# A change to a kernel

A Trainium2 kernel in Tile for eight cores. Each change is traced through the code before it is run; then its result is given, and at the end why.

## The inputs

From the reference program:

~~~python
kernel_name = 'mk_seq_preln_d1_jaxref_r2_18dd4c'
_drawn_inputs = setup_float32
def setup_float32(seed: int=0):
    np.random.seed(seed)
    _w = jnp.asarray
    def _L0_attn_setup():
        import jax, jax.numpy as jnp
        import numpy as np
        N_HEADS = 16
        WINDOW = 128
        def _sliding_window_bias(seq_len: int) -> jnp.ndarray:
            i = jnp.arange(seq_len)[:, None]
            j = jnp.arange(seq_len)[None, :]
            allowed = jnp.abs(i - j) <= WINDOW
            return jnp.where(allowed, 0.0, -jnp.inf).astype(jnp.float32)
        key = jax.random.key(0)
        ks = jax.random.split(key, 6)
        B, S, D = (2, 1024, 512)
        std = 0.02
        x = jax.random.normal(ks[0], (B, S, D), dtype=jnp.float32)
        wq = jax.random.normal(ks[1], (D, D), dtype=jnp.float32) * std
        wk = jax.random.normal(ks[2], (D, D), dtype=jnp.float32) * std
        wv = jax.random.normal(ks[3], (D, D), dtype=jnp.float32) * std
        wo = jax.random.normal(ks[4], (D, D), dtype=jnp.float32) * std
        bq = jnp.zeros((D,), jnp.float32)
        bk = jnp.zeros((D,), jnp.float32)
        bv = jnp.zeros((D,), jnp.float32)
        bo = jnp.zeros((D,), jnp.float32)
        return {'x': x, 'wq': wq, 'bq': bq, 'wk': wk, 'bk': bk, 'wv': wv, 'bv': bv, 'wo': wo, 'bo': bo}
    _L0_attn_in = _L0_attn_setup()
    def _L0_ffn_setup():
        import jax, jax.numpy as jnp
        import numpy as np
        IN_FEATURES = 512
        OUT_FEATURES = 512
        B, S = (8, 2048)
        key = jax.random.key(0)
        kx, kw = jax.random.split(key)
        x = jax.random.normal(kx, (B, S, IN_FEATURES), dtype=jnp.float32)
        weight = jax.random.normal(kw, (OUT_FEATURES, IN_FEATURES), dtype=jnp.float32) * 0.1
        bias = jnp.zeros((OUT_FEATURES,), dtype=jnp.float32)
        return {'x': x, 'weight': weight, 'bias': bias}
    _L0_ffn_in = _L0_ffn_setup()
    _d = {'L0_attn_x': _L0_attn_in['x'], 'L0_attn_wq': _L0_attn_in['wq'], 'L0_attn_bq': _L0_attn_in['bq'], 'L0_attn_wk': _L0_attn_in['wk'], 'L0_attn_bk': _L0_attn_in['bk'], 'L0_attn_wv': _L0_attn_in['wv'], 'L0_attn_bv': _L0_attn_in['bv'], 'L0_attn_wo': _L0_attn_in['wo'], 'L0_attn_bo': _L0_attn_in['bo'], 'L0_ffn_weight': _L0_ffn_in['weight'], 'L0_ffn_bias': _L0_ffn_in['bias']}
    _x0 = _d['L0_attn_x']
    _d['L0_attn_x'] = jax.random.normal(jax.random.fold_in(jax.random.key(0), 1), (4, 2048, 512), dtype=_x0.dtype)
    del _x0
    return _d
def setup_float32(seed=0):
    import zlib
    import numpy as np
    out = dict(_drawn_inputs(seed))
    spreads = {'L0_attn_bq': (0.0, 0.8),
     'L0_attn_bk': (0.0, 0.8),
     'L0_attn_bv': (0.0, 0.1),
     'L0_attn_bo': (0.0, 0.1),
     'L0_ffn_bias': (0.0, 0.1)}
    factors = {'L0_attn_wq': 7.621, 'L0_attn_wk': 7.45, 'L0_attn_wv': 3.438}
    for name, (base, spread) in spreads.items():
        noise = np.random.default_rng([zlib.crc32(name.encode()), seed]).standard_normal(out[name].shape)
        drawn = base * np.exp(spread * noise) if base else spread * noise
        out[name] = jnp.asarray(drawn.astype(out[name].dtype))
    for name, factor in factors.items():
        out[name] = (out[name] * factor).astype(out[name].dtype)
    return out
def setup_inputs():
    return {k: jnp.asarray(v).astype(jnp.bfloat16) for k, v in setup_float32(0).items()}
~~~

## The kernel

This version passes the check below.

~~~python
from concourse import bass, mybir
from concourse.libnrt import (
    PhysicalAddress,
    get_dma_mask_from_physical,
    logical_to_physical_core_id,
)
ET = mybir.EngineType
AF = mybir.ActivationFunctionType
OP = mybir.AluOpType
AX = mybir.AxisListType
BF = mybir.dt.bfloat16
F16 = mybir.dt.float16
F32 = mybir.dt.float32
NB = 8
NK = 9
H = 16
SCALE = 32 ** -0.5
GAMMA = 0.5 * 3.63 * 32 ** 0.5
R_MIN, R_MAX = 1e-36, 1e32
L_MIN = 1e-37
MAGIC = 1536.0
GROUP = [list(range(8))]
def input_shard_spec():
    return {"L0_attn_x": (("core_a", "core_b"), None, None)}
def row_view(ap_1d, n=128):
    return ap_1d.unsqueeze(0).partition_broadcast(n) if ap_1d.ndim == 1 else ap_1d
def kernel(tc, ins, outs):
    nc = tc.nc
    out = outs[0]
    x = ins["L0_attn_x"]
    with (
        tc.sbuf_pool(name="cst", bufs=1) as cst,
        tc.sbuf_pool(name="wk", bufs=2) as wk,
        tc.psum_pool(name="ps", bufs=1) as ps,
    ):
        ha = nc.scalar.partition_id() % 2
        hs = nc.sync.partition_id() % 2
        xt = cst.tile([128, NK, 512], BF, name="xt")
        def load_x(i, eng):
            off = (ha if eng is nc.scalar else hs) * (1920 - 256 * i) + 128 * i
            eng.dma_start(out=xt[:, i, :], in_=x[0, bass.ds(off, 128), :])
        wT = {}
        def load_w(n, eng):
            wT[n] = cst.tile([128, 4, 512], BF, name="T" + n)
            eng.dma_start_transpose(out=wT[n][:], in_=ins[n][:, :])
        brow = cst.tile([1, 2, 512], BF, name="brow")
        bv = cst.tile([128, 512], BF, name="bv")
        bo = cst.tile([128, 512], BF, name="bo")
        fb = cst.tile([128, 512], BF, name="fb")
        nc.gpsimd.dma_start(out=brow[:, 0, :], in_=ins["L0_attn_bq"][:].unsqueeze(0))
        nc.gpsimd.dma_start(out=brow[:, 1, :], in_=ins["L0_attn_bk"][:].unsqueeze(0))
        ones = cst.tile([128, 128], BF, name="ones")
        nc.gpsimd.memset(ones[:], 1.0)
        ident = cst.tile([128, 128], BF, name="ident")
        nc.gpsimd.affine_select(out=ident[:], in_=ones[:], pattern=[[-1, 128]], compare_op=OP.is_equal, fill=0.0, base=0, channel_multiplier=1)
        still = cst.tile([128, 512], BF, name="still")
        nc.vector.memset(still[:], 0.0)
        cb = cst.tile([128, 2], F32, name="cb")
        nc.vector.memset(cb[:, 0:1], 1e-5)
        nc.vector.memset(cb[:, 1:2], 1e-12)
        magic = cst.tile([128, 1], F32, name="magic")
        nc.vector.memset(magic[:], MAGIC)
        AB = cst.tile([128, 3, 128], BF, name="AB")
        for k, s in enumerate((1, -1, 1)):
            nc.gpsimd.affine_select(out=AB[:, k, :], in_=ones[:], pattern=[[-s, 128]], compare_op=OP.is_ge, fill=0.0, base=0, channel_multiplier=s)
        BD = cst.tile([128, 4, 4, 32], BF, name="BD")
        SEL = cst.tile([128, 4, 128], BF, name="SEL")
        nc.vector.memset(BD[:], 0.0)
        for g in range(4):
            for j in range(4):
                nc.gpsimd.memset(BD[32 * j:32 * j + 32, g, j, g:g + 1], 1.0)
        selc = cst.tile([128, 4], BF, name="selc")
        msk = cst.tile([128, 2, 128], BF, name="msk")
        gh = nc.gpsimd.partition_id() % 2
        nc.gpsimd.tensor_copy(msk[:], AB[:, bass.ds(gh, 2), :])
        nc.gpsimd.dma_start(out=bv[:], in_=ins["L0_attn_bv"][:].partition_broadcast(128))
        nc.gpsimd.dma_start(out=bo[:], in_=ins["L0_attn_bo"][:].partition_broadcast(128))
        nc.gpsimd.dma_start(out=fb[:], in_=ins["L0_ffn_bias"][:].partition_broadcast(128))
        bcol = cst.tile([128, 8], F32, name="bcol")
        xnT = cst.tile([128, NK, 4, 128], BF, name="xnT")
        QT = cst.tile([128, NB, 4, 128], BF, name="QT")
        KT = cst.tile([128, NK, 4, 128], BF, name="KT")
        V1 = cst.tile([128, NK, H, 33], BF, name="V1")
        nc.gpsimd.memset(V1[:, :, :, 32:33], 1.0)
        CT = cst.tile([128, NB, 128], BF, name="CT")
        R = cst.tile([128, NB, H], F32, name="R")
        x1 = cst.tile([128, NB, 512], F32, name="x1")
        zb = cst.tile([128, NB, 512], BF, name="zb")
        zm = cst.tile([128, NB + 1], F32, name="zm")
        safe = cst.tile([128, NB, H], F32, name="safe")
        cr = cst.tile([128, 512], F32, name="cr")
        bvc = cst.tile([128, 4], BF, name="bvc")
        tr = cst.tile([128, 4, 512], F16, name="tr")
        rsum = cst.tile([128, 512], F16, name="rsum")
        o12 = cst.tile([128, 128], F16, name="o12")
        onesf = cst.tile([128, 128], F32, name="onesf")
        identf = cst.tile([128, 2, 128], F32, name="identf")
        wsc = cst.tile([128, 3], F32, name="wsc")
        def mm_tile(tag="mm"):
            return ps.tile([128, 512], F32, name=tag, bufs=1)
        def pair(dtype=F32, shape=(2, 512)):
            return ps.tile([128, *shape], dtype, name="S", bufs=3)
        def bias_columns():
            p = mm_tile("pv")
            for t in range(2):
                for c in range(4):
                    nc.tensor.matmul(p[:, 4 * t + c:4 * t + c + 1], lhsT=brow[:, t, 128 * c:128 * c + 128], rhs=ones[0:1, 0:1], start=True, stop=True)
            nc.vector.tensor_copy(bcol[:], p[:, 0:8])
        mvs, rss, mvt = {}, {}, {}
        def stats(key, src, t=None, k=0):
            st = wk.tile([128, 6], F32, name=key[0] + "st", bufs=4)
            nc.vector.bn_stats(st[:], src)
            if t is None or t not in mvt:
                mvt[t] = wk.tile([128, 2, 2], F32, name="mv", bufs=6)
            mv = mvt[t][:, k, :]
            nc.vector.bn_aggr(mv, st[:])
            mvs[key] = mv
        def rstd(*keys, t=None):
            rs = wk.tile([128, 2], F32, name="rs", bufs=6)
            lo, hi = (0, 2) if len(keys) == 2 else (1, 2) if t is not None and keys[0][0] == "a" else (0, 1)
            nc.scalar.activation(rs[:, lo:hi], mvt[t][:, lo:hi, 1], AF.Ln, bias=cb[:, 0:1])
            nc.scalar.activation(rs[:, lo:hi], rs[:, lo:hi], AF.Exp, scale=-0.5)
            for k, key in zip(range(lo, hi), keys):
                rss[key] = rs[:, k:k + 1]
        def norm1(b, pe=False):
            xn = wk.tile([128, 512], BF, name="xn", bufs=3)
            nc.vector.tensor_scalar(xn[:], xt[:, b, :], mvs["a", b][:, 0:1], rss["a", b], OP.subtract, OP.mult)
            if not pe:
                nc.sync.dma_start_transpose(out=xnT[:, b], in_=xn[:])
            return xn
        def pe_transpose(dst, src, copy, tag="mm"):
            p = ps.tile([128, 4, 128], BF, name=tag, bufs=1)
            for k in range(4):
                nc.tensor.transpose(p[:, k, :], src[:, 128 * k:128 * k + 128], ident[:])
            copy(dst, p[:])
        def vcopy(d, s):
            nc.vector.tensor_copy(d, s)
        def acopy(d, s):
            nc.scalar.activation(d, s, AF.Copy)
        pj = {}
        def proj_mm(key, w, b, p=None):
            p = mm_tile() if p is None else p
            for c in range(4):
                for k in range(4):
                    nc.tensor.matmul(p[:, 128 * c:128 * c + 128], lhsT=w[:, k, 128 * c:128 * c + 128], rhs=xnT[:, b, k, :], start=(k == 0), stop=(k == 3))
            pj[key] = p
        def evict(key, dst, col, b):
            nc.vector.tensor_tensor(dst[:, b], pj.pop(key)[:].rearrange("p (c t) -> p c t", c=4), bcol[:, col:col + 4].unsqueeze(2).broadcast_to([128, 4, 128]), OP.add)
        def proj(dst, w, col, b, p=None):
            proj_mm("p", w, b, p)
            evict("p", dst, col, b)
        sqs = {}
        def square(b, eng):
            sq = wk.tile([128, 4, 128], BF, name="sq", bufs=2)
            if eng == "act":
                nc.scalar.activation(sq[:], QT[:, b], AF.Square)
            else:
                nc.vector.tensor_tensor(sq[:], QT[:, b], QT[:, b], OP.mult)
            sqs[b] = sq
        def free_half(i, hf):
            return pvs[i, hf][:, 4:8, :].rearrange("p h d -> p (h d)")
        def qnorm(b, p):
            for g in range(4):
                nc.tensor.matmul(p[:, 0:128], lhsT=BD[:, g].rearrange("p a b -> p (a b)"), rhs=sqs[b][:, g, :], start=(g == 0), stop=(g == 3))
            n2 = wk.tile([128, 128], F32, name="n2", bufs=2)
            nc.scalar.activation(n2[:], p[:, 0:128], AF.Ln, bias=cb[:, 1:2], scale=GAMMA * GAMMA)
            nc.scalar.activation(CT[:, b, :], n2[:], AF.Exp, scale=0.5)
        def v_proj(b, tag="mm", eng=None):
            p = mm_tile(tag)
            for k in range(4):
                nc.tensor.matmul(p[:], lhsT=xnT[:, b, k, :], rhs=wT["L0_attn_wv"][:, k, :], start=(k == 0), stop=(k == 3))
            src = p[:].rearrange("p (h d) -> p h d", d=32)
            if eng is None:
                nc.scalar.activation(V1[:, b, :, 0:32], src, AF.Copy)
            else:
                eng.tensor_copy(V1[:, b, :, 0:32], src)
        def residual_bias():
            p = mm_tile()
            for c in range(4):
                nc.tensor.matmul(p[:, c:c + 1], lhsT=bv[0:1, 128 * c:128 * c + 128], rhs=ones[0:1, 0:1], start=True, stop=True)
            nc.vector.tensor_copy(bvc[:], p[:, 0:4])
        def residual_row():
            p = mm_tile()
            for k in range(4):
                nc.tensor.matmul(p[:], lhsT=bvc[:, k:k + 1].broadcast_to([128, 128]), rhs=wT["L0_attn_wo"][:, k, :], start=(k == 0), stop=(k == 3))
            nc.vector.tensor_tensor(cr[:], p[:], bo[:], OP.add)
        def resid(i):
            nc.gpsimd.tensor_tensor(x1[:, i, :], xt[:, i, :], cr[:], OP.add)
        Ps, os_, oTs, pvs = {}, {}, {}, {}
        def pieces(i):
            return [i] + ([i - 1] if i else []) + [i + 1]
        def scores(i, g, between=None):
            kbs = pieces(i)
            n = 128 * len(kbs)
            Sp = [pair(), pair()]
            S = [Sp[j // 2][:, j % 2, :] for j in range(4)]
            for j in range(4):
                r = slice(32 * j, 32 * j + 32)
                nc.tensor.matmul(S[j][:, :n].rearrange("p (t q) -> p t q", q=128), lhsT=SEL[r, g, :], rhs=CT[r, i, :].unsqueeze(1).broadcast_to([32, len(kbs), 128]), start=True, stop=False)
            for t, kb in enumerate(kbs):
                for j in range(4):
                    r = slice(32 * j, 32 * j + 32)
                    nc.tensor.matmul(S[j][:, 128 * t:128 * t + 128], lhsT=KT[r, kb, g, :], rhs=QT[r, i, g, :], start=False, stop=(t == len(kbs) - 1))
            P = wk.tile([128, 4, 384], BF, name="P", bufs=3)
            for k in range(2):
                nc.scalar.activation(P[:, 2 * k:2 * k + 2, :n], Sp[k][:, :, :n], AF.Exp, scale=SCALE)
                if k == 0 and between:
                    between()
            Ps[i, g] = P
        def mask(i, g, jj, eng):
            kbs = pieces(i)
            n = 128 * len(kbs)
            m = msk[:] if i else msk[:, 1:2, :]
            e = Ps[i, g][:, jj:jj + 2, 128:n].rearrange("p j (t q) -> p j t q", q=128)
            eng.tensor_tensor(e, e, m.unsqueeze(1).broadcast_to([128, 2, len(kbs) - 1, 128]), OP.mult)
        def values(i, g):
            kbs = pieces(i)
            P = Ps.pop((i, g))
            if g % 2 == 0:
                pvs[i, g // 2] = ps.tile([128, 8, 33], F32, name="pv", bufs=1)
            pv = pvs[i, g // 2]
            for j in range(4):
                for t, kb in enumerate(kbs):
                    nc.tensor.matmul(pv[:, 4 * (g % 2) + j, :], lhsT=P[:, j, 128 * t:128 * t + 128], rhs=V1[:, kb, 4 * g + j, :], start=(t == 0), stop=(t == len(kbs) - 1))
        def outputs(i, hf, dma=True):
            pv = pvs.pop((i, hf))
            if hf == 0:
                os_[i] = wk.tile([128, 512], BF, name="o", bufs=2)
            h0 = 8 * hf
            nc.vector.tensor_scalar(R[:, i, h0:h0 + 8], pv[:, :, 32], L_MIN, None, OP.max)
            nc.vector.reciprocal(R[:, i, h0:h0 + 8], R[:, i, h0:h0 + 8])
            nc.vector.tensor_tensor(os_[i][:, 32 * h0:32 * h0 + 256].rearrange("p (h d) -> p h d", d=32), pv[:, :, 0:32], R[:, i, h0:h0 + 8].unsqueeze(2).broadcast_to([128, 8, 32]), OP.mult)
            if hf:
                if dma and i < NB - 2:
                    oTs[i] = wk.tile([128, 4, 128], BF, name="oT", bufs=2)
                    nc.sync.dma_start_transpose(out=oTs[i][:], in_=os_[i][:])
        def check_rows(lo, hi):
            nc.vector.tensor_scalar(safe[:, lo:hi], R[:, lo:hi], R_MAX, None, OP.is_le)
            nc.vector.scalar_tensor_tensor(safe[:, lo:hi], R[:, lo:hi], R_MIN, safe[:, lo:hi], OP.is_ge, OP.mult)
        def oT_half(i, hf, eng):
            if i not in oTs:
                oTs[i] = wk.tile([128, 4, 128], BF, name="oT", bufs=2)
            p = mm_tile()[:, 0:128].bitcast(BF).rearrange("p (k t) -> p k t", k=2)
            for k in range(2):
                c = 256 * hf + 128 * k
                nc.tensor.transpose(p[:, k, :], os_[i][:, c:c + 128], ident[:])
            eng.tensor_copy(oTs[i][:, 2 * hf:2 * hf + 2, :], p)
        def wo_half(i, p, hf, more=False):
            for k in (2 * hf, 2 * hf + 1):
                nc.tensor.matmul(p[:], lhsT=oTs[i][:, k, :], rhs=wT["L0_attn_wo"][:, k, :], start=(k == 0 and not more), stop=(k == 3))
        def warm_up(n, tag="pv", w=None):
            w = mm_tile(tag)[:] if w is None else w
            for _ in range(n):
                nc.tensor.matmul(w, lhsT=still[:, 0:128], rhs=still[:, 0:w.shape[-1]], start=True, stop=True)
        def ffn_bias(i):
            nc.gpsimd.tensor_tensor(x1[:, i, :], x1[:, i, :], fb[:], OP.add)
        def wo(i):
            p = mm_tile()
            for k in range(4):
                nc.tensor.matmul(p[:], lhsT=oTs[i][:, k, :], rhs=wT["L0_attn_wo"][:, k, :], start=(k == 0), stop=(k == 3))
            nc.vector.tensor_tensor(x1[:, i, :], p[:], x1[:, i, :], OP.add)
        def norm2(i, p=None):
            src = x1[:, i, :] if p is None else p[:]
            nc.vector.tensor_scalar(zb[:, i, :], src, mvs["b", i][:, 0:1], rss["b", i], OP.subtract, OP.mult)
        def absmax(i):
            nc.vector.tensor_reduce(zm[:, i:i + 1], zb[:, i, :], AX.X, OP.max, apply_absolute_value=True)
        every = cst.tile([128, 8, NB + 1], F32, name="every")
        zTs = {}
        def z_tile():
            for k in range(2):
                zTs[k] = pair(BF, (4, 4, 128))
        def zslot(i):
            return {0: 0, 3: 1, 1: 2, 2: 3}.get(i, i)
        def zT(i):
            return zTs[zslot(i) // 4][:, zslot(i) % 4]
        def z_transpose(i):
            for k in range(4):
                nc.tensor.transpose(zT(i)[:, k, :], zb[:, i, 128 * k:128 * k + 128], ident[:])
        fp = {}
        fps = {}
        def cols(i):
            return [slice(0, 512)] if i else [slice(0, 256), slice(256, 512)]
        parts = [(i, c) for i in range(NB) for c in cols(i)]
        def correct(n):
            i, c = parts[n]
            fp[n] = mm_tile(("mm", "pv")[n % 3]) if n % 3 < 2 else fps[0][:, 0, :]
            nc.tensor.matmul(fp[n][:, c], lhsT=o12[:], rhs=rsum[:, c], start=True, stop=False)
        ws = cst.tile([128, 4], F32, name="ws")
        wsum = cst.tile([128, 1], F32, name="wsum")
        oh = cst.tile([128, 128], F16, name="oh")
        nc.gpsimd.memset(oh[:], 1.0)
        nc.gpsimd.memset(onesf[:], 1.0)
        nc.gpsimd.memset(o12[:], -MAGIC / 128)
        tn = cst.tile([128, 512], F16, name="tn")
        def tern_scale(k):
            nc.vector.tensor_reduce(ws[:, k:k + 1], wT["L0_ffn_weight"][:, k], AX.X, OP.add, apply_absolute_value=True)
        def tern_bcast(p):
            nc.tensor.matmul(p[:, 0:4], lhsT=onesf[:], rhs=ws[:], start=True, stop=True)
            nc.vector.tensor_reduce(wsum[:], p[:, 0:4], AX.X, OP.add)
            for k, f in enumerate((1.0, 0.5, -0.5)):
                nc.vector.tensor_scalar(wsc[:, k:k + 1], wsum[:], f / (512 * 512), None, OP.mult)
        def tern_quant(k):
            w = wT["L0_ffn_weight"][:, k]
            nc.vector.tensor_scalar(tn[:], w, wsc[:, 2:3], None, OP.is_lt)
            nc.vector.scalar_tensor_tensor(tr[:, k], w, wsc[:, 1:2], tn[:], OP.is_gt, OP.subtract)
        def tern_sum():
            p = mm_tile()
            for k in range(4):
                nc.tensor.matmul(p[:], lhsT=oh[:], rhs=tr[:, k, :], start=(k == 0), stop=(k == 3))
            nc.scalar.activation(rsum[:], p[:], AF.Copy)
        with tc.manual_schedule(engines={ET.PE, ET.Activation, ET.DVE, ET.Pool, ET.SP}):
            for n in ("wq", "wk", "wv"):
                load_w("L0_attn_" + n, nc.sync)
            load_x(0, nc.scalar)
            load_x(1, nc.scalar)
            nc.scalar.preload_act_table_set("natural_log_exp_and_others")
            load_x(2, nc.scalar)
            for i in range(3, NK):
                load_x(i, nc.sync)
            with nc.allow_low_precision(reason="0/1 sums are exact"):
                nc.vector.tensor_reduce(selc[:], ident[:].rearrange("p (j c) -> p c j", c=32)[:, 0:4, :], AX.X, OP.add)
            nc.vector.tensor_scalar(SEL[:], selc[:].unsqueeze(2).broadcast_to([128, 4, 128]), -1.0, None, OP.mult)
            nc.vector.tensor_scalar(identf[:, 0, :], ident[:], 1.0 / 127.0, None, OP.mult)
            nc.vector.tensor_copy(identf[:, 1, :], ident[:])
            warm_up(12)
            stats(("a", 0), xt[:, 0, :])
            rstd(("a", 0))
            stats(("a", 1), xt[:, 1, :])
            rstd(("a", 1))
            xn0 = norm1(0, pe=True)
            xn1 = norm1(1, pe=True)
            pe_transpose(xnT[:, 0], xn0, vcopy, "pv")
            pe_transpose(xnT[:, 1], xn1, acopy, "mm")
            bias_columns()
            stats(("a", 2), xt[:, 2, :])
            rstd(("a", 2))
            proj_mm("q", wT["L0_attn_wq"], 0, pair()[:, 0, :])
            proj_mm("k", wT["L0_attn_wk"], 0, pair()[:, 0, :])
            evict("q", QT, 0, 0)
            square(0, "dve")
            residual_bias()
            proj_mm("k1", wT["L0_attn_wk"], 1, pair()[:, 0, :])
            evict("k", KT, 4, 0)
            norm1(2)
            load_w("L0_attn_wo", nc.sync)
            load_w("L0_ffn_weight", nc.sync)
            qnorm(0, mm_tile())
            evict("k1", KT, 4, 1)
            v_proj(0, "pv", nc.vector)
            units = [(i, g) for i in range(NB) for g in range(4)]
            pending = []
            def flush():
                while pending:
                    outputs(*pending.pop())
            for u, (i, g) in enumerate(units):
                last = i == NB - 1
                scores(i, g, (lambda: qnorm(i + 1, free_half(i, 0))) if g == 2 and not last else None)
                if g == 1 and i >= 3:
                    ffn_bias(i - 3)
                if (i, g) == (1, 1):
                    resid(0)
                if i and g == (1 if last else 3):
                    resid(i)
                mask(i, g, 0, nc.gpsimd)
                if u:
                    mask(*units[u - 1], 2, nc.vector)
                flush()
                if u == 0:
                    stats(("a", 3), xt[:, 3, :])
                    rstd(("a", 3))
                if g == 0 and 1 <= i and i + 3 < NK:
                    norm1(i + 3)
                if (i, g) == (0, 1):
                    norm1(3)
                if g == 0 and 3 <= i < NB - 1:
                    norm2(i - 3)
                if g == 1 and 2 <= i < NB - 1:
                    stats(("b", i - 2), x1[:, i - 2, :], i, 0)
                if g == 1 and 3 <= i < NB - 1:
                    absmax(i - 3)
                if (i, g) == (6, 3):
                    norm2(4)
                if g == 2 and i + 4 < NK:
                    stats(("a", i + 4), xt[:, i + 4, :], i, 1)
                if g == (3 if i < 6 else 2) and i < NB - 1:
                    ks = ([("b", i - 2)] if i >= 2 else []) + ([("a", i + 4)] if i + 4 < NK else [])
                    rstd(*ks, t=i)
                if (i, g) in ((0, 3), (1, 0), (1, 1), (1, 3)):
                    tern_scale({(0, 3): 0, (1, 0): 1, (1, 1): 2, (1, 3): 3}[i, g])
                if (i, g) == (2, 0):
                    tern_bcast(free_half(1, 1))
                if last:
                    if g == 2:
                        wo(6)
                    if g < 2:
                        oT_half(6, g, nc.vector)
                    if g == 0:
                        warm_up(6, w=free_half(6, 1))
                if u == 0:
                    v_proj(1)
                    proj(QT, wT["L0_attn_wq"], 0, 1, mm_tile("pv"))
                if g == (1 if i == 0 else 0) and not last:
                    square(i + 1, "act")
                if g == 0 and 2 <= i < NB - 1:
                    wo(i - 2)
                if (i, g) == (1, 0):
                    residual_row()
                if g == 1 and i + 2 < NK:
                    v_proj(i + 2)
                if g == 2 and i + 2 < NK:
                    proj(KT, wT["L0_attn_wk"], 4, i + 2)
                if g == 3 and i + 2 < NB:
                    proj(QT, wT["L0_attn_wq"], 0, i + 2)
                if (i, g) == (6, 3):
                    wo(5)
                if u:
                    pi, pg = units[u - 1]
                    values(pi, pg)
                    if pg % 2:
                        pending.append((pi, pg // 2))
                if last:
                    flush()
                    if g == 0:
                        absmax(4)
                        stats(("b", 5), x1[:, 5, :])
                        rstd(("b", 5))
                    if g == 1:
                        norm2(5)
                        warm_up(8, w=free_half(7, 0))
                    if g == 2:
                        absmax(5)
                if (i, g) in ((2, 1), (3, 3), (4, 3), (5, 2)):
                    tern_quant(i - 2)
            mask(*units[-1], 2, nc.vector)
            stats(("b", NB - 2), x1[:, NB - 2, :])
            tern_sum()
            e = NB - 1
            rstd(("b", e - 1))
            oT_half(e, 0, nc.vector)
            pw = pair()[:, 0, :]
            values(e, 3)
            nc.tensor.matmul(pw[:], lhsT=identf[:, 1, :], rhs=x1[:, e, :], start=True, stop=False)
            outputs(e, 1)
            z_tile()
            norm2(e - 1)
            oT_half(e, 1, nc.vector)
            nc.vector.memset(every[:], 0.0)
            absmax(e - 1)
            wo_half(e, pw, 0, True)
            wo_half(e, pw, 1, True)
            for i in range(4):
                z_transpose(i)
            stats(("b", e), pw[:])
            rstd(("b", e))
            check_rows(0, NB)
            nc.vector.tensor_reduce(zm[:, NB:], safe[:], AX.XY, OP.min)
            norm2(e, pw)
            absmax(e)
            nc.scalar.activation(x1[:, e, :], pw[:], AF.Copy)
            ffn_bias(e - 2)
            ffn_bias(e - 1)
            ffn_bias(e)
            for i in range(4, NB - 1):
                z_transpose(i)
            warm_up(4, "mm")
            z_transpose(e)
            correct(0)
            correct(1)
        recv = cst.tile([128, NB, 7, 512], BF, name="recv")
        m8 = cst.tile([128, 1], F32, name="m8")
        ok8 = cst.tile([128, 1], F32, name="ok8")
        okn = cst.tile([1, 1], mybir.dt.int32, name="okn")
        isc = cst.tile([128, 3], F32, name="isc")
        fin = cst.tile([128, NB, 512], BF, name="fin")
        def feed_forward():
            fps[0] = pair()
            with tc.collective(replica_groups=GROUP, shared_outs=[every[:], recv[:]], sems=10) as cc:
                inc = cc.remote_dma_broadcast_einops(every[:], zm[:], remote_sem=cc.sems[9], repeat="R p f -> S p R f")
                cc.wait_inc(cc.sems[9], inc, acquire=[every[:]])
                nc.vector.tensor_reduce(m8[:], every[:, :, 0:NB], AX.XY, OP.max)
                p = fps[0][:, 1, 0:128]
                nc.tensor.matmul(p, lhsT=m8[:].broadcast_to([128, 128]), rhs=identf[:, 0, :], start=True, stop=True)
                nc.vector.tensor_reduce(isc[:, 0:1], p, AX.X, OP.max)
                nc.vector.reciprocal(isc[:, 1:2], isc[:, 0:1])
                with tc.manual_schedule(engines={ET.PE, ET.Activation, ET.DVE}):
                    warm_up(4, w=fps[0][:, 1, :])
                    qs = {}
                    def scaled(i):
                        qs[i] = wk.tile([128, 512], F16, name="q", bufs=4)
                        z = zT(i).rearrange("p k t -> p (k t)")
                        if i == 0:
                            nc.vector.tensor_scalar(qs[i][:], z, isc[:, 1:2], MAGIC, OP.mult, OP.add)
                        else:
                            nc.scalar.activation(qs[i][:], z, AF.Identity, scale=isc[:, 1:2], bias=magic[:])
                    def clamp(i):
                        nc.vector.tensor_scalar(qs[i][:], qs[i][:], MAGIC + 127.0, MAGIC - 128.0, OP.min, OP.max)
                    def ffn(n):
                        i, c = parts[n]
                        for k in range(4):
                            nc.tensor.matmul(fp[n][:, c], lhsT=qs[i][:, 128 * k:128 * k + 128], rhs=tr[:, k, c], start=False, stop=(k == 3))
                    def finish(n):
                        i, c = parts[n]
                        nc.vector.scalar_tensor_tensor(fin[:, i, c], fp[n][:, c], isc[:, 2:3], x1[:, i, c], OP.mult, OP.add)
                    for i in range(3):
                        scaled(i)
                    clamp(0)
                    nc.vector.tensor_tensor(isc[:, 2:3], isc[:, 0:1], wsc[:, 0:1], OP.mult)
                    clamp(1)
                    ffn(0)
                    ffn(1)
                    correct(2)
                    ffn(2)
                    finish(0)
                    correct(3)
                    for n in range(1, len(parts)):
                        finish(n)
                        if n + 1 < NB:
                            clamp(n + 1)
                            ffn(n + 2)
                        if n + 2 < NB:
                            scaled(n + 2)
                            correct(n + 3)
                    nc.vector.tensor_reduce(ok8[:], every[:, :, NB:], AX.XY, OP.min)
                    p = mm_tile("pv")
                    nc.tensor.matmul(p[:, 0:1], lhsT=onesf[:], rhs=ok8[:], start=True, stop=True)
                    nc.vector.tensor_copy(okn[:], p[0:1, 0:1])
                for arm in tc.SwitchCoreId([ET.Pool, ET.SP], n=128):
                    rank = arm.logical % 8
                    base = arm.logical - rank
                    root = logical_to_physical_core_id(base, arm.node_id_4)
                    pa = PhysicalAddress.from_phys(root, node_id=arm.node_id_4)
                    if rank:
                        mask = get_dma_mask_from_physical(int(arm) % 128, root)
                        slot = 4 * (rank % 2) + rank // 2 - 1
                        for n, (i, c) in enumerate(parts):
                            cc.remote_dma(recv[:, i, slot, c], fin[:, i, c], remote_sem=cc.sems[n], pid=pa.pnc, routing_id=pa.rid, dma_engine_mask=mask)
                    else:
                        inc = sum(
                            get_dma_mask_from_physical(logical_to_physical_core_id(base + r, arm.node_id_4), root).bit_count()
                            for r in range(1, 8)
                        )
                        for n, (i, c) in enumerate(parts):
                            lo = slice(128 * i, 128 * i + 128)
                            hi = slice(1920 - 128 * i, 2048 - 128 * i)
                            nc.gpsimd.dma_start(out=out[0, lo, c], in_=fin[:, i, c])
                            cc.wait_inc(cc.sems[n], inc, acquire=[recv[:, i, :, c]])
                            nc.sync.dma_start(out=out[1:4, lo, c].rearrange("b p f -> p b f"), in_=recv[:, i, 0:3, c])
                            nc.sync.dma_start(out=out[0:4, hi, c].rearrange("b p f -> p b f"), in_=recv[:, i, 3:7, c])
        def attend_exact(i):
            kbs = pieces(i)
            n = 128 * len(kbs)
            MT = wk.tile([128, 4, 32], BF, name="MT", bufs=1)
            nc.vector.memset(MT[:], 0.0)
            for g in range(4):
                Sp = [pair(), pair()]
                for t, kb in enumerate(kbs):
                    for j in range(4):
                        r = slice(32 * j, 32 * j + 32)
                        nc.tensor.matmul(Sp[j // 2][:, j % 2, 128 * t:128 * t + 128], lhsT=QT[r, i, g, :], rhs=KT[r, kb, g, :], start=True, stop=True)
                far = far2[:, 0 if i else 1:2, :].rearrange("p t k -> p (t k)")
                for k, S in enumerate(Sp):
                    nc.vector.tensor_tensor(S[:, :, 128:n], S[:, :, 128:n], far.unsqueeze(1).broadcast_to([128, 2, n - 128]), OP.add)
                    nc.vector.tensor_reduce(MT[:, 2 * k:2 * k + 2, g], S[:, :, 0:n], AX.X, OP.max)
            p = ps.tile([128, 128], BF, name="mm", bufs=1)
            nc.tensor.transpose(p[:], MT[:].rearrange("p j c -> p (j c)"), ident[:])
            nc.vector.tensor_copy(CT[:, i, :], p[:])
            for g in range(4):
                scores(i, g)
                m = msk[:, 0 if i else 1:2, :].rearrange("p t k -> p (t k)")
                for jj in (0, 2):
                    e = Ps[i, g][:, jj:jj + 2, 128:n]
                    nc.vector.scalar_tensor_tensor(e, e, 1e30, m.unsqueeze(1).broadcast_to([128, 2, n - 128]), OP.min, OP.mult)
                values(i, g)
                if g % 2:
                    outputs(i, g // 2, False)
            oTs.pop(i, None)
            oT_half(i, 0, nc.vector)
            oT_half(i, 1, nc.vector)
            nc.vector.tensor_tensor(x1[:, i, :], xt[:, i, :], cr[:], OP.add)
            wo(i)
            stats(("b", i), x1[:, i, :])
            rstd(("b", i))
            norm2(i)
            absmax(i)
            ffn_bias(i)
        feed_forward()
        n_ok = nc.values_load(okn[:], min_val=0, max_val=128)
        with tc.If(n_ok < 128):
            far2 = wk.tile([128, 2, 128], F32, name="far2", bufs=1)
            fh = 1 - nc.gpsimd.partition_id() % 2
            nc.gpsimd.tensor_copy(far2[:], AB[:, bass.ds(fh, 2), :])
            nc.vector.tensor_scalar(far2[:], far2[:], 1.0, 1e30, OP.subtract, OP.mult)
            for i in range(NB):
                attend_exact(i)
            z_tile()
            for i in range(NB):
                z_transpose(i)
            nc.vector.memset(every[:], 0.0)
            correct(0)
            correct(1)
            feed_forward()
~~~

## The check

Each version is built for the chip and then run in the instruction-level simulator with its race detector on. The run must end, and the outputs must be finite and agree with the reference within bounds. A version can fail by a data race, a semaphore race, a deadlock, NaN or inf, wrong values, a read of memory that it has not written, or a refusal by the build. The simulator fills memory that was never written with NaN and refuses most reads of bytes that still belong to an earlier tile. Tile gives a tile its slot at its first write; tiles of one tag take their slots in the order in which the code first writes them, while other ready work may be reordered; a deadlock over slots is found when the kernel is built.

## Change 1, to the kernel above

~~~diff
--- before.py
+++ after.py
@@ -299,10 +299,12 @@
             nc.vector.tensor_reduce(wsum[:], p[:, 0:4], AX.X, OP.add)
             for k, f in enumerate((1.0, 0.5, -0.5)):
                 nc.vector.tensor_scalar(wsc[:, k:k + 1], wsum[:], f / (512 * 512), None, OP.mult)
-        def tern_quant(k):
+        def tern_quant(k, step):
             w = wT["L0_ffn_weight"][:, k]
-            nc.vector.tensor_scalar(tn[:], w, wsc[:, 2:3], None, OP.is_lt)
-            nc.vector.scalar_tensor_tensor(tr[:, k], w, wsc[:, 1:2], tn[:], OP.is_gt, OP.subtract)
+            if step == 0:
+                nc.gpsimd.tensor_scalar(tn[:], w, wsc[:, 2:3], None, OP.is_lt)
+            else:
+                nc.gpsimd.scalar_tensor_tensor(tr[:, k], w, wsc[:, 1:2], tn[:], OP.is_gt, OP.subtract)
         def tern_sum():
             p = mm_tile()
             for k in range(4):
@@ -361,6 +363,8 @@
                     resid(0)
                 if i and g == (1 if last else 3):
                     resid(i)
+                if g % 2 == 0 and (2, 2) <= (i, g) <= (6, 0):
+                    tern_quant(i - 2 if g else i - 3, 0 if g else 1)
                 mask(i, g, 0, nc.gpsimd)
                 if u:
                     mask(*units[u - 1], 2, nc.vector)
@@ -422,15 +426,14 @@
                     flush()
                     if g == 0:
                         absmax(4)
+                    if g == 1:
                         stats(("b", 5), x1[:, 5, :])
                         rstd(("b", 5))
-                    if g == 1:
-                        norm2(5)
                         warm_up(8, w=free_half(7, 0))
                     if g == 2:
+                        norm2(5)
+                    if g == 3:
                         absmax(5)
-                if (i, g) in ((2, 1), (3, 3), (4, 3), (5, 2)):
-                    tern_quant(i - 2)
             mask(*units[-1], 2, nc.vector)
             stats(("b", NB - 2), x1[:, NB - 2, :])
             tern_sum()
~~~

### Trace

1. The diff, hunk by hunk.
 - `tern_quant(k, step)`: the threshold compare into `tn` and the fused compare-and-subtract into `tr[:, k]` move from VectorE to GpSimd, one call per step. Buffers: `wT["L0_ffn_weight"]`, `wsc`, `tn`, `tr`, all in SBUF.
 - Unit loop: a new call under `g % 2 == 0 and (2, 2) <= (i, g) <= (6, 0)`, before `mask(i, g, 0, nc.gpsimd)`.
 - Last row: `stats(("b", 5))` and `rstd(("b", 5))` go from g=0 to g=1, `norm2(5)` from g=1 to g=2, `absmax(5)` from g=2 to g=3. `warm_up(8, w=free_half(7, 0))` stays at g=1. Tags `bst`, `mv` and `rs` are concerned.
 - The old calls at (2,1), (3,3), (4,3) and (5,2) are removed.

2. Are all four weight slices quantised, each with step 0 before step 1? The condition is a tuple comparison. With g=2, i runs over 2, 3, 4, 5, because (6,2) exceeds (6,0): `k = i - 2` gives 0, 1, 2, 3 with step 0. With g=0, (2,0) is below the bound, so i runs over 3, 4, 5, 6: `k = i - 3` gives 0, 1, 2, 3 with step 1. The trip order is (2,2) k0 s0, (3,0) k0 s1, (3,2) k1 s0, (4,0) k1 s1, and so on to (5,2) k3 s0, (6,0) k3 s1. Every step 1 reads the `tn` of its own k. Complete.

3. `tn` is one buffer. Could step 0 of k=1 overwrite it while step 1 of k=0 still reads? Both are GpSimd instructions in the order (3,0), then (3,2), and each access covers the same 128 partitions. The Trainium skill's GPSIMD page warns that consecutive Pool instructions are not a barrier when a core reads partitions that another core wrote. Here every operand is elementwise over partitions 0-127, so core k reads and writes only its own 16 partitions. Any wait still needed comes from Tile's dependency tracking, as `tn[:]` and `tr[:, k]` are named tiles.

4. Who writes `wsc` before (2,2)? `tern_bcast(free_half(1, 1))` runs at (2,0) and writes columns 0, 1 and 2 on VectorE. The Pool compare reads `wsc[:, 2:3]` at (2,2), a cross-engine read after write that Tile tracks. `ws` is filled by `tern_scale` at (0,3), (1,0), (1,1) and (1,3), all earlier. The weight tile was loaded by a DMA before the loop. Written in time.

5. Can the new Pool wait close a cycle? Pool at (2,2) waits for VectorE work of (2,0), before which VectorE holds `mask(1, 3, 2)`, `outputs` and norms. The PE part of `tern_bcast` follows `scores(2, 0)` and earlier values, whose Pool masks, up to unit (1,2), precede (2,2) on Pool. The chain points backwards only. At (3,0) to (6,0) Pool waits on nothing newer than its own preceding instruction. No cycle.

6. `tern_sum()` after the loop reads `tr[:, k]` for k=0..3 on PE. The last writer is the Pool instruction at (6,0). It used to be VectorE at (5,2); the new write-to-read edge crosses Pool to PE, and the tile name is unchanged. In `feed_forward`, `tr` is only read. Ordered.

7. Are the operands legal on GpSimd? `w` is bf16 SBUF, `wsc` columns are [128,1] F32 SBUF, and `tn` and `tr` are F16 SBUF. None lies in PSUM, which is the engine's stated ban. The pointer scalar and the two-op form are the new instruction kinds on this engine: the existing Pool code uses `tensor_tensor`, `tensor_copy`, `memset` and `affine_select`. The Trainium skill does not say whether the fused scalar-tensor-tensor form has a Pool implementation. This remains a residual risk of a build refusal.

8. Do the values stay the same? `is_lt` and `is_gt` yield 0 or 1, and the difference is -1, 0 or 1, exact in F16. The GPSIMD page says ordinary elementwise work computes in fp32, and the inputs are bf16 against F32 thresholds, so the comparison is that of the old code.

9. The moved norm of row 5. `wo(5)` at (6,3) writes `x1[:, 5]`; `stats(("b", 5))` at (7,1) reads it later. With `t=None`, `stats` takes a fresh `mv` tile as `mvt[None]`, and `rstd(("b", 5))` reads `mvt[None]` at once, with lo=0 and hi=1. The next None call is `stats(("b", 6))` after the loop, so the entry is not replaced in between. `norm2(5)` at (7,2) uses `mvs` and `rss` of row 5. With six buffers for `mv` and `rs` and no further allocation of either before (7,2), neither slot is recycled.

10. Does anything alter `x1[:, 5]` between stats and norm? `ffn_bias(i - 3)` at (7,1) handles row 4, whose `norm2(4)` came at (6,3). Row 5 gets its bias through `ffn_bias(e - 2)` after the loop, behind `norm2(5)`. `resid(7)` touches row 7 only.

11. `absmax(5)` at (7,3) reads `zb[:, 5]` after (7,2) and writes `zm[:, 5:6]`, sent only in `feed_forward`. `z_transpose(5)` sits after the loop. Nothing needed it earlier.

12. Could `rstd` at (7,1) block ScalarE in a cycle? It waits for VectorE's stats at (7,1), behind `mask(7, 0, 2)` and `oT_half(6, 1)`. The mask needs the exponentials of (7,0), already ahead on ScalarE; the half transpose needs PE work issued after `scores(7, 1)`, whose exponentials also precede `rstd`. No loop. `warm_up(8)` writes `free_half(7, 0)` after `values(7, 0)` created it and before `values(7, 1)`, whose start flags overwrite it.

13. Weighing: order, coverage, slots and values all close. The riskiest new access is the Pool `scalar_tensor_tensor` into `tr[:, k]`; its data is closed by `tern_quant(i - 2 if g else i - 3, 0 if g else 1)`, which pairs each step. Only the engine's acceptance of that form is not settled. The forecast is a pass, with a build refusal as the main alternative.

Verdict before the run: it passes the check (chance of passing: 73 in 100).

### Result

The version was refused by the build.

~~~text
ValueError: I-1015: Engine Pool is invalid for TensorScalarPtr instruction. Must be DVE. A scalar_tensor_tensor runs only on the Vector engine (DVE), and the compiler refuses the program. Use nc.vector.scalar_tensor_tensor
~~~

## Trying a fix

Step 7 raised this risk: the refused form is `nc.gpsimd.scalar_tensor_tensor` into `tr[:, k]`, which the message names TensorScalarPtr on Engine Pool. The repair can form compare minus `tn` with other instructions; two on Pool keep the quantisation off VectorE. Every other printed `scalar_tensor_tensor` is on `nc.vector`.

~~~diff
--- before.py
+++ after.py
@@ -305,5 +305,6 @@
                 nc.gpsimd.tensor_scalar(tn[:], w, wsc[:, 2:3], None, OP.is_lt)
             else:
-                nc.gpsimd.scalar_tensor_tensor(tr[:, k], w, wsc[:, 1:2], tn[:], OP.is_gt, OP.subtract)
+                nc.gpsimd.tensor_scalar(tr[:, k], w, wsc[:, 1:2], None, OP.is_gt)
+                nc.gpsimd.tensor_tensor(tr[:, k], tr[:, k], tn[:], OP.subtract)
         def tern_sum():
             p = mm_tile()
~~~

The refused form is gone. The compare writes 0 or 1 into `tr[:, k]` and the subtraction leaves -1, 0 or 1, exact in F16. Both are elementwise over the same partitions, with no new tile and no new cross-engine edge. The remaining risk is that Pool also refuses `tensor_scalar` with a column operand, which step 0 already uses and the first message may have hidden. A pass is more likely. Chance of passing: 84 in 100.

The patched version passed the check.

The run confirms that the compare, the subtraction and step 0's `tensor_scalar` with a column operand are accepted on Pool, and that the outputs agree within bounds; the patched version was not run on a chip. The patch cures the fault and keeps the quantisation on GpSimd. It gives up the fused form: step 1 now issues two Pool instructions per slice, four more in all. The printed code shows no other place to mend.

## Why change 1 failed

The build accepts a `scalar_tensor_tensor` only on VectorE; the rule comes from its message, which names the engine and the instruction form and no operand. No order of events matters. Before the change the same operands stood in `nc.vector.scalar_tensor_tensor`, and that engine choice is what protected the line.

On a chip. The build refuses this version, so no program exists and nothing reaches a chip.

The trace in hindsight. Step 7 reached the deciding call and noted that the fused form was new on this engine, but left it as "a residual risk of a build refusal"; step 13 then ranked it below a pass. Legal memory and dtypes were given too much weight. The printed code gave a warning: before the change each `scalar_tensor_tensor`, in `check_rows`, `tern_quant`, `finish` and `attend_exact`, was issued on `nc.vector`, while GpSimd's two-tensor arithmetic was all `tensor_tensor`.

Step 7 also counted the column operand among the new kinds on this engine, which is true. The patched version keeps it in `nc.gpsimd.tensor_scalar` and passes, so a column operand alone is not what the build refuses.

Steps 2 and 8 hold, and the patched version rests on them: each step 1 reads the `tn` of its own k, and the difference of two 0/1 results is exact in F16.

To carry over. When a change moves an instruction to another engine, check that the exact instruction form is accepted there, apart from its operands and memory. For `scalar_tensor_tensor` on GpSimd the answer is no: the build accepts it only on VectorE.
